# Feed-forward tail: the final down-projection tile split into two column halves, with its gating, residual add and store reworked

A Trainium2 kernel in raw Bass, reviewed for correctness before it was run.

## The reference

~~~python
import numpy as np
import jax
import jax.numpy as jnp
def _softmax(x, axis=-1):
    return jax.nn.softmax(x, axis=axis)
def _gelu(x):
    return jax.nn.gelu(x, approximate=True)
def _silu(x):
    return jax.nn.silu(x)
def _sigmoid(x):
    return jax.nn.sigmoid(x)
def _layernorm(x, axis=-1, eps=1e-05):
    m = jnp.mean(x, axis=axis, keepdims=True)
    v = jnp.var(x, axis=axis, keepdims=True)
    return (x - m) / jnp.sqrt(v + eps)
def _scatter_add(tgt, idx, src, axis=0):
    return tgt.at[idx].add(src)
def _segment_sum(src, seg, n):
    return jax.ops.segment_sum(src, seg, n)
kernel_name = 'mk_adaln_d1_jaxref_r4_19ba95'
def setup_inputs(seed: int=0):
    np.random.seed(seed)
    _w = jnp.asarray
    def _L0_attn_setup():
        import jax, jax.numpy as jnp
        import numpy as np
        from jax import lax
        D_MODEL = 512
        D_STATE = 128
        D_CONV = 4
        EXPAND = 2
        HEADDIM = 64
        NGROUPS = 1
        CHUNK = 64
        D_INNER = EXPAND * D_MODEL
        NHEADS = D_INNER // HEADDIM
        CONV_DIM = D_INNER + 2 * NGROUPS * D_STATE
        D_IN_PROJ = 2 * D_INNER + 2 * NGROUPS * D_STATE + NHEADS
        B_SZ = 1
        L_SEQ = 512
        def _segsum_exp(x):
            l = x.shape[-1]
            cs = jnp.cumsum(x, axis=-1)
            diff = cs[..., :, None] - cs[..., None, :]
            mask = jnp.tril(jnp.ones((l, l), dtype=bool))
            return jnp.exp(jnp.where(mask, diff, 0.0)) * mask
        def _ssd(X, A, B, C, block):
            b, l, h, p = X.shape
            c = l // block
            Xb = X.reshape(b, c, block, h, p)
            Ab = A.reshape(b, c, block, h).transpose(0, 3, 1, 2)
            Bb = B.reshape(b, c, block, -1)
            Cb = C.reshape(b, c, block, -1)
            A_cumsum = jnp.cumsum(Ab, axis=-1)
            L = _segsum_exp(Ab)
            Y_diag = jnp.einsum('bcln,bcsn,bhcls,bcshp->bclhp', Cb, Bb, L, Xb)
            decay_states = jnp.exp(A_cumsum[:, :, :, -1:] - A_cumsum)
            states = jnp.einsum('bcln,bhcl,bclhp->bchpn', Bb, decay_states, Xb)
            init = jnp.zeros_like(states[:, :1])
            states = jnp.concatenate([init, states], axis=1)
            chunk_sum = jnp.pad(A_cumsum[:, :, :, -1], ((0, 0), (0, 0), (1, 0)))
            decay_chunk = _segsum_exp(chunk_sum)
            new_states = jnp.einsum('bhzc,bchpn->bzhpn', decay_chunk, states)
            states, final_state = (new_states[:, :-1], new_states[:, -1])
            state_decay_out = jnp.exp(A_cumsum)
            Y_off = jnp.einsum('bcln,bchpn,bhcl->bclhp', Cb, states, state_decay_out)
            Y = (Y_diag + Y_off).reshape(b, l, h, p)
            return (Y, final_state)
        def _forward(u, W_in, W_conv, b_conv, dt_bias, A_log, Dp, norm_w, W_out):
            b, l, _ = u.shape
            zxbcdt = u @ W_in.T
            z = zxbcdt[..., :D_INNER]
            xBC = zxbcdt[..., D_INNER:D_INNER + CONV_DIM]
            dt_raw = zxbcdt[..., D_INNER + CONV_DIM:]
            dt = jax.nn.softplus(dt_raw + dt_bias)
            xBC_t = xBC.transpose(0, 2, 1)
            conv = lax.conv_general_dilated(xBC_t, W_conv, (1,), [(D_CONV - 1, 0)], dimension_numbers=('NCH', 'OIH', 'NCH'), feature_group_count=CONV_DIM)
            xBC = jax.nn.silu(conv + b_conv[None, :, None]).transpose(0, 2, 1)
            x = xBC[..., :D_INNER]
            Bm = xBC[..., D_INNER:D_INNER + NGROUPS * D_STATE]
            Cm = xBC[..., D_INNER + NGROUPS * D_STATE:]
            X = x.reshape(b, l, NHEADS, HEADDIM)
            A = -jnp.exp(A_log)
            Y, _ = _ssd(X, dt * A, Bm, Cm, CHUNK)
            y = Y + Dp[None, None, :, None] * X
            y = y.reshape(b, l, D_INNER)
            y = y * jax.nn.silu(z)
            y = y * lax.rsqrt(jnp.mean(y * y, axis=-1, keepdims=True) + 1e-05) * norm_w
            return y @ W_out.T
        key = jax.random.key(seed)
        ks = jax.random.split(key, 8)
        u = jax.random.normal(ks[0], (B_SZ, L_SEQ, D_MODEL), jnp.float32)
        W_in = jax.random.normal(ks[1], (D_IN_PROJ, D_MODEL), jnp.float32) * D_MODEL ** (-0.5)
        W_conv = jax.random.normal(ks[2], (CONV_DIM, 1, D_CONV), jnp.float32) * 0.2
        b_conv = jax.random.normal(ks[3], (CONV_DIM,), jnp.float32) * 0.02
        dt_bias = jax.random.normal(ks[4], (NHEADS,), jnp.float32) * 0.5 - 4.0
        A_log = jax.random.uniform(ks[5], (NHEADS,), jnp.float32, minval=0.0, maxval=2.0)
        Dp = jnp.ones((NHEADS,), jnp.float32)
        norm_w = jnp.ones((D_INNER,), jnp.float32)
        W_out = jax.random.normal(ks[6], (D_MODEL, D_INNER), jnp.float32) * D_INNER ** (-0.5)
        return {'u': u, 'W_in': W_in, 'W_conv': W_conv, 'b_conv': b_conv, 'dt_bias': dt_bias, 'A_log': A_log, 'Dp': Dp, 'norm_w': norm_w, 'W_out': W_out}
    _L0_attn_in = _L0_attn_setup()
    def _L0_ffn_setup():
        import jax, jax.numpy as jnp
        import numpy as np
        DIM = 512
        HID = 1408
        ZERO_POINT = 128.0
        def _qlinear(x, wq, scale):
            W = (wq.astype(jnp.float32) - ZERO_POINT) * scale[:, None]
            return jnp.einsum('bsd,hd->bsh', x, W)
        key = jax.random.key(seed)
        ks = jax.random.split(key, 7)
        B, S = (4, 512)
        sg = jax.random.uniform(ks[1], (HID,)) * (0.02 / np.sqrt(DIM)) + 0.0001
        su = jax.random.uniform(ks[3], (HID,)) * (0.02 / np.sqrt(DIM)) + 0.0001
        sd = jax.random.uniform(ks[5], (DIM,)) * (0.02 / np.sqrt(HID)) + 0.0001
        return {'x': jax.random.normal(ks[0], (B, S, DIM), dtype=jnp.float32), 'wq_gate': jax.random.randint(ks[2], (HID, DIM), 0, 64, dtype=jnp.int32), 's_gate': sg, 'wq_up': jax.random.randint(ks[4], (HID, DIM), 0, 64, dtype=jnp.int32), 's_up': su, 'wq_down': jax.random.randint(ks[6], (DIM, HID), 0, 64, dtype=jnp.int32), 's_down': sd}
    _L0_ffn_in = _L0_ffn_setup()
    _L0_c = _w((lambda *s: np.random.randn(*s).astype(np.float32) * 0.05)(2, 512))
    _L0_wmod = _w((lambda *s: np.random.randn(*s).astype(np.float32) * 0.05)(512, 6 * 512) * 512 ** (-0.5))
    _d = {'L0_attn_u': _L0_attn_in['u'], 'L0_attn_W_in': _L0_attn_in['W_in'], 'L0_attn_W_conv': _L0_attn_in['W_conv'], 'L0_attn_b_conv': _L0_attn_in['b_conv'], 'L0_attn_dt_bias': _L0_attn_in['dt_bias'], 'L0_attn_A_log': _L0_attn_in['A_log'], 'L0_attn_Dp': _L0_attn_in['Dp'], 'L0_attn_norm_w': _L0_attn_in['norm_w'], 'L0_attn_W_out': _L0_attn_in['W_out'], 'L0_ffn_wq_gate': _L0_ffn_in['wq_gate'], 'L0_ffn_s_gate': _L0_ffn_in['s_gate'], 'L0_ffn_wq_up': _L0_ffn_in['wq_up'], 'L0_ffn_s_up': _L0_ffn_in['s_up'], 'L0_ffn_wq_down': _L0_ffn_in['wq_down'], 'L0_ffn_s_down': _L0_ffn_in['s_down'], 'L0_c': _L0_c, 'L0_wmod': _L0_wmod}
    _x0 = _d['L0_attn_u']
    _d['L0_attn_u'] = jax.random.normal(jax.random.fold_in(jax.random.key(seed), 1), (2, 2048, 512), dtype=_x0.dtype)
    del _x0
    return _d
def reference(L0_attn_u, L0_attn_W_in, L0_attn_W_conv, L0_attn_b_conv, L0_attn_dt_bias, L0_attn_A_log, L0_attn_Dp, L0_attn_norm_w, L0_attn_W_out, L0_ffn_wq_gate, L0_ffn_s_gate, L0_ffn_wq_up, L0_ffn_s_up, L0_ffn_wq_down, L0_ffn_s_down, L0_c, L0_wmod):
    def _L0_attn_ref(u, W_in, W_conv, b_conv, dt_bias, A_log, Dp, norm_w, W_out):
        import jax, jax.numpy as jnp
        import numpy as np
        from jax import lax
        D_MODEL = 512
        D_STATE = 128
        D_CONV = 4
        EXPAND = 2
        HEADDIM = 64
        NGROUPS = 1
        CHUNK = 64
        D_INNER = EXPAND * D_MODEL
        NHEADS = D_INNER // HEADDIM
        CONV_DIM = D_INNER + 2 * NGROUPS * D_STATE
        D_IN_PROJ = 2 * D_INNER + 2 * NGROUPS * D_STATE + NHEADS
        B_SZ = 1
        L_SEQ = 512
        def _segsum_exp(x):
            l = x.shape[-1]
            cs = jnp.cumsum(x, axis=-1)
            diff = cs[..., :, None] - cs[..., None, :]
            mask = jnp.tril(jnp.ones((l, l), dtype=bool))
            return jnp.exp(jnp.where(mask, diff, 0.0)) * mask
        def _ssd(X, A, B, C, block):
            b, l, h, p = X.shape
            c = l // block
            Xb = X.reshape(b, c, block, h, p)
            Ab = A.reshape(b, c, block, h).transpose(0, 3, 1, 2)
            Bb = B.reshape(b, c, block, -1)
            Cb = C.reshape(b, c, block, -1)
            A_cumsum = jnp.cumsum(Ab, axis=-1)
            L = _segsum_exp(Ab)
            Y_diag = jnp.einsum('bcln,bcsn,bhcls,bcshp->bclhp', Cb, Bb, L, Xb)
            decay_states = jnp.exp(A_cumsum[:, :, :, -1:] - A_cumsum)
            states = jnp.einsum('bcln,bhcl,bclhp->bchpn', Bb, decay_states, Xb)
            init = jnp.zeros_like(states[:, :1])
            states = jnp.concatenate([init, states], axis=1)
            chunk_sum = jnp.pad(A_cumsum[:, :, :, -1], ((0, 0), (0, 0), (1, 0)))
            decay_chunk = _segsum_exp(chunk_sum)
            new_states = jnp.einsum('bhzc,bchpn->bzhpn', decay_chunk, states)
            states, final_state = (new_states[:, :-1], new_states[:, -1])
            state_decay_out = jnp.exp(A_cumsum)
            Y_off = jnp.einsum('bcln,bchpn,bhcl->bclhp', Cb, states, state_decay_out)
            Y = (Y_diag + Y_off).reshape(b, l, h, p)
            return (Y, final_state)
        def _forward(u, W_in, W_conv, b_conv, dt_bias, A_log, Dp, norm_w, W_out):
            b, l, _ = u.shape
            zxbcdt = u @ W_in.T
            z = zxbcdt[..., :D_INNER]
            xBC = zxbcdt[..., D_INNER:D_INNER + CONV_DIM]
            dt_raw = zxbcdt[..., D_INNER + CONV_DIM:]
            dt = jax.nn.softplus(dt_raw + dt_bias)
            xBC_t = xBC.transpose(0, 2, 1)
            conv = lax.conv_general_dilated(xBC_t, W_conv, (1,), [(D_CONV - 1, 0)], dimension_numbers=('NCH', 'OIH', 'NCH'), feature_group_count=CONV_DIM)
            xBC = jax.nn.silu(conv + b_conv[None, :, None]).transpose(0, 2, 1)
            x = xBC[..., :D_INNER]
            Bm = xBC[..., D_INNER:D_INNER + NGROUPS * D_STATE]
            Cm = xBC[..., D_INNER + NGROUPS * D_STATE:]
            X = x.reshape(b, l, NHEADS, HEADDIM)
            A = -jnp.exp(A_log)
            Y, _ = _ssd(X, dt * A, Bm, Cm, CHUNK)
            y = Y + Dp[None, None, :, None] * X
            y = y.reshape(b, l, D_INNER)
            y = y * jax.nn.silu(z)
            y = y * lax.rsqrt(jnp.mean(y * y, axis=-1, keepdims=True) + 1e-05) * norm_w
            return y @ W_out.T
        return _forward(u, W_in, W_conv, b_conv, dt_bias, A_log, Dp, norm_w, W_out)
    def _L0_ffn_ref(x, wq_gate, s_gate, wq_up, s_up, wq_down, s_down):
        import jax, jax.numpy as jnp
        import numpy as np
        DIM = 512
        HID = 1408
        ZERO_POINT = 128.0
        def _qlinear(x, wq, scale):
            W = (wq.astype(jnp.float32) - ZERO_POINT) * scale[:, None]
            return jnp.einsum('bsd,hd->bsh', x, W)
        gate = _qlinear(x, wq_gate, s_gate)
        gate = jax.nn.silu(gate)
        up = _qlinear(x, wq_up, s_up)
        return _qlinear(gate * up, wq_down, s_down)
    x = L0_attn_u
    mod = (_silu(L0_c) @ L0_wmod).reshape(L0_c.shape[0], 6, 1, -1)
    sa, ca, ga, sb, cb, gb = (mod[:, 0], mod[:, 1], mod[:, 2], mod[:, 3], mod[:, 4], mod[:, 5])
    ga = (2 * (ga >= 0) - 1) * jnp.maximum(jnp.abs(ga), 0.25)
    gb = (2 * (gb >= 0) - 1) * jnp.maximum(jnp.abs(gb), 0.25)
    h = _layernorm(x, axis=-1) * (1 + ca) + sa
    x = x + ga * _L0_attn_ref(h, L0_attn_W_in, L0_attn_W_conv, L0_attn_b_conv, L0_attn_dt_bias, L0_attn_A_log, L0_attn_Dp, L0_attn_norm_w, L0_attn_W_out)
    h = _layernorm(x, axis=-1) * (1 + cb) + sb
    x = x + gb * _L0_ffn_ref(h, L0_ffn_wq_gate, L0_ffn_s_gate, L0_ffn_wq_up, L0_ffn_s_up, L0_ffn_wq_down, L0_ffn_s_down)
    return x
_drawn_inputs = setup_inputs
def setup_inputs(seed=0):
    import zlib
    import numpy as np
    out = dict(_drawn_inputs(seed))
    spreads = {'L0_attn_Dp': (1.0, 0.578), 'L0_attn_norm_w': (1.0, 0.2)}
    factors = {'L0_ffn_s_gate': 8.0, 'L0_ffn_s_up': 8.0, 'L0_ffn_s_down': 8.0}
    for name, (base, spread) in spreads.items():
        noise = np.random.default_rng([zlib.crc32(name.encode()), seed]).standard_normal(out[name].shape)
        drawn = base * np.exp(spread * noise) if base else spread * noise
        out[name] = jnp.asarray(drawn.astype(out[name].dtype))
    for name, factor in factors.items():
        out[name] = (out[name] * factor).astype(out[name].dtype)
    return out
~~~

## The kernel before

This version passed the check below.

Parts that the change does not touch are left out, as marked.

~~~python
from contextlib import ExitStack
import concourse.bass as bass
from concourse import mybir
F32 = mybir.dt.float32
FR = mybir.dt.float32r
I32 = mybir.dt.int32
ALU = mybir.AluOpType
ACT = mybir.ActivationFunctionType
AX_X = mybir.AxisListType.X
P = 128
EPS = 1e-5
FLOOR = 0.25
ZERO_POINT = 128.0
EXACT_SQUARE = 4096.0 ** 2
def count(n, per, c):
    return n * per + c
def before(n):
    return n - 1
def after(n):
    return n + 1
def wait(eng, sem, n, per, c):
    v = count(n, per, c)
# ... lines 23 to 35 left out
class Setup:
    ROWS = 3
    GROUP = 32
    def __init__(self, nc, T, A, sem):
        self.nc, self.T, self.A = nc, T, A
        KD = T.D // P
# ... lines 42 to 76 left out
    def load_params(self, act):
        T, A = self.T, self.A
# ... lines 79 to 88 left out
    def sync(self, sp, load_x):
        nc, T, A = self.nc, self.T, self.A
        KF = len(self.wo_stage)
# ... lines 92 to 116 left out
        for k in range(KF):
            if k in (2, 3):
                sp.wait_ge(self.win_low, k + 2)
            elif k == 5:
                sp.wait_ge(self.win_low, len(self.stage))
            sp.dma_start(self.wo_stage[k], T.woutT[k * P:(k + 1) * P, :]).then_inc(self.wout_in, 16)
        sp.dma_start(A.Wo[:], T.woutT[KF * P:, :].rearrange("(k p) n -> p k n", p=P)).then_inc(self.wout_in, 16)
# ... lines 124 to 146 left out
    def low(self, dve, i):
        A = self.A
# ... lines 149 to 172 left out
    def read_gate_row(self, act, b):
        act.wait_ge(self.rows_done, b + 1)
        self.nc.scalar.activation(self.T.gate_row[b][:], self.A.psum[5 + b][:], ACT.Copy).then_inc(self.rows_read, 1)
    def wout_hi(self, act):
        A = self.A
        act.wait_ge(self.wout_in, 16 * (len(self.wo_stage) + 1))
        for k, w in enumerate(self.wo_stage):
            self.nc.scalar.activation(A.Wohi[:, k, :], w, ACT.Identity, scale=A.normw[:, k:k + 1]) \
                .then_inc(self.wout_high, 1)
    def wout_scale(self, act):
        A, KF = self.A, len(self.wo_stage)
# ... lines 184 to 202 left out
    def vector(self, dve, stats, norm, split_h):
        stats()
        dve.wait_ge(self.const_step, 6)
        self.nc.vector.tensor_reduce(self.A.pick[:], self.A.ident[:].rearrange("p (k j) -> p j k", j=self.GROUP)[:, 0:2, :],
                                     AX_X, ALU.add).then_inc(self.pick_done, 1)
        norm()
        self.vectors(dve, 0)
# ... lines 210 to 224 left out
    def gate(self, dve, s):
# ... lines 226 to 229 left out
        dve.wait_ge(self.gate_step, 4 * i + 1)
        nc.vector.tensor_scalar(t[:], t[:], -1.0, None, ALU.add).then_inc(self.gate_step, 1)
        dve.wait_ge(self.gate_step, 4 * i + 2)
        nc.vector.tensor_tensor(g[:], self.cols[s], t[:], ALU.mult).then_inc(self.gate_step, 1)
# ... lines 234 to 240 left out
    def scale_gate(self, dve):
        T, A = self.T, self.A
        self.nc.vector.tensor_tensor(T.gate2c[:], T.gate2c[:], A.sdown.unsqueeze(2).broadcast_to([P, T.D // P, 2]),
                                     ALU.mult).then_inc(self.gate_step, 1)
    def tensor(self, pe, transpose_ln):
        pe.wait_ge(self.silu_c_done, 1)
        self.section(pe, 0)
# ... lines 248 to 253 left out
    def section(self, pe, s):
        KD = self.T.D // P
# ... lines 256 to 264 left out
    def turn_cols(self, pe, s):
        A = self.A
# ... lines 267 to 269 left out
        elif s:
            pe.wait_ge(self.cols_read, min(s, 2) if s < 3 else s - 1)
        if s == 0:
            pe.wait_ge(self.pick_done, 1)
# ... lines 274 to 277 left out
    def turn_params(self, pe):
        T, A = self.T, self.A
# ... lines 280 to 286 left out
    def gate_rows(self, pe):
        A = self.A
# ... lines 289 to 295 left out
def mixer_stage(nc, T, A, ff, ctx):
    D, DI, H, HD = T.D, T.DI, T.H, T.HD
    KD, KI = D // P, DI // P
    KF = KI - 1
    MX = T.CD // P
    SC, NC = T.SC, T.SC // P
    N = 2 * T.S // SC
    HH = H // 2
    W = HH * HD
    SP_STEPS = 17
    T_USES, A_USES = 12, 18
    X0 = DI + H
    ZQ = T.ZQ
    Z = DI - ZQ
    sem = lambda name: ctx.enter_context(nc.semaphore(name))
# ... lines 311 to 338 left out
    PARTS = ((0, 0), (0, 1), (1, 0))
    A_ORDER = [("zdt", 0), ("zdt", 1)] + [("m", m) for m in range(9)] + [("out", 0)] + \
              [("m", m) for m in range(9, MX)] + [("z", j) for j in range(4)] + [("out", 1)]
    T_ORDER = [("x", 0, 0), ("x", 0, 1), ("x", 0, 2), ("x", 1, 0), ("x", 1, 1), ("x", 1, 2),
# ... lines 343 to 382 left out
    block = ctx.enter_context(nc.Block())
    def turns(prologue, first, turn):
        prologue()
        first()
# ... lines 387 to 390 left out
    NWQ = T.wq.shape[0] // P
    EXTRA = (6, 11)
# ... lines 393 to 410 left out
    def _(sp):
# ... lines 412 to 433 left out
        def load_resid(u, b, c):
# ... lines 435 to 438 left out
            if u == 0 and c == 0:
                sp.wait_ge(setup.wout_low, KF)
            sp.dma_start(A.xr[:], rows(x_d, 1 - b, u, c)).then_inc(resid_in, 16)
        def store_x1(u, b, c):
            wait(sp, out_step, u, 2 * NC, 2 * (c + 1))
            sp.dma_start(rows(x1_d, 1 - b, u, c), A.xr[:]).then_inc(x1_out[c], 16)
        def turn(n, b):
            u = before(n)
# ... lines 447 to 491 left out
    def _(pool):
# ... lines 493 to 523 left out
        def residual(n, u, b, c):
            a_wait(pool, a_emptied, n, ("out", c), 1)
            nc.gpsimd.tensor_tensor(A.ob[:], A.ob[:], T.gate_row[1 - b][:], ALU.mult).then_inc(out_step, 1)
            wait(pool, out_step, u, 2 * NC, 2 * c + 1)
            wait(pool, resid_in, u, NC * 16, (c + 1) * 16)
            nc.gpsimd.tensor_tensor(A.xr[:], A.ob[:], A.xr[:], ALU.add).then_inc(out_step, 1)
        def turn(n, b):
            u = before(n)
# ... lines 532 to 545 left out
    def _(act):
        def evac_ln(n, b, turn_n):
            for j in range(2):
# ... lines 549 to 551 left out
                for q in range(2):
                    k = 2 * j + q
                    last = nc.scalar.activation(h32[:, k, :], ps[:, q * SC:(q + 1) * SC], ACT.Identity,
                                                bias=T.modc[:, 2 * (n == N), k, b:b + 1],
                                                scale=T.modc[:, 2 * (n == N) + 1, k, b:b + 1])
                last.then_inc(t_emptied, 1)
        def widen(n, s):
            wait(act, wq_in, wq_chunk(n, s), 16, 16)
# ... lines 560 to 577 left out
        def evac_tile(n, b, m):
# ... lines 579 to 581 left out
            wait(act, tail_step, n, 2, 0)
            wait_for(act, yoff_done, yoff_count(before(n), 0) if n else 0)
            nc.scalar.activation(A.raw[:, m, 3:3 + SC], ps[:, 0:SC], ACT.Copy)
            nc.scalar.activation(A.xc[b][:, m, :], ps[:, 0:SC], ACT.Identity, bias=A.bconv[:, m:m + 1],
# ... lines 586 to 641 left out
        def exp_decay(u, c, f):
# ... lines 643 to 646 left out
            for h in range(HH):
                o = c * H + f * HH + h
                last = nc.scalar.activation(x[:, h, :], x[:, h, :], ACT.Relu, bias=A.s3[:, o:o + 1], scale=-1.0)
            last.then_inc(diff_done, 1)
            wait(act, diff_done, u, 2 * NC, 2 * c + f + 1)
            nc.scalar.activation(x, x, ACT.Exp, scale=-1.0).then_inc(decay_done, 1)
# ... lines 653 to 659 left out
        def scale_out(n, u, c):
            ps = a_wait(act, a_filled, n, ("out", c), 1)
            wait(act, rs_step, u, 2 * NC, 2 * c + 2)
            wait(act, out_step, u, 2 * NC, 2 * c)
            nc.scalar.activation(A.ob[:], ps[:], ACT.Identity, scale=A.rs[:, c:c + 1]).then_inc(a_emptied, 1)
        def first():
            n, b = 0, 0
            setup.exp_A(act)
# ... lines 668 to 831 left out
    def _(dve):
# ... lines 833 to 855 left out
        def conv(n, b, m, j):
# ... lines 857 to 863 left out
            nc.vector.scalar_tensor_tensor(A.xc[b][:, m, :], A.raw[:, m, j:j + SC], A.wconv[:, m, j:j + 1],
                                           A.xc[b][:, m, :], ALU.mult, ALU.add).then_inc(done, 1)
        def tails(n, b):
            if n == N - 1:
# ... lines 868 to 969 left out
        def read_ydiag(n, u, c, f):
            wait(dve, ydiag_done, u, 2 * NC, 2 * c + f + 1)
            wait(dve, XD_done, u, NC, c + 1)
            nc.vector.tensor_tensor(A.XD[:, f * W:(f + 1) * W], ydiag_bank(n, f)[:, 0:W], A.XD[:, f * W:(f + 1) * W],
                                    ALU.add).then_inc(ydiag_read, 1)
        def gate(n, u, b, c):
            wait(dve, ydiag_read, u, 2 * NC, 2 * c + 2)
# ... lines 977 to 979 left out
            else:
                y = A.yt
                wait_for(dve, yoff_read, yoff_count(u, 2 * c + 2))
                nc.vector.tensor_tensor(A.yt[:], A.yt[:], A.XD[:], ALU.add).then_inc(y_summed, 1)
                wait_for(dve, y_summed, summed_count(u, c + 1))
            a_wait(dve, a_emptied, u, ("z", 2 * c + 1), 1)
# ... lines 986 to 989 left out
        def read_state(u, b, c, f):
# ... lines 991 to 996 left out
            else:
                wait_for(dve, S_step, S_count(u, 4 * c + 2))
                nc.vector.tensor_tensor(s, state[:, 0:W], s, ALU.add).then_inc(S_step, 1)
        def low_g(n, u, c, f):
            wait(dve, ghi_done, u, 2 * NC, 2 * c + f + 1)
# ... lines 1002 to 1014 left out
        def prologue():
            setup.vector(dve, lambda: [stats(0, c) for c in range(NC)], lambda: [norm(0, -1, c) for c in range(NC)],
                         lambda: [split_h(0, -1, c) for c in range(NC)])
        def first():
            n, b = 0, 0
            dve.wait_ge(setup.row_in, 16 * setup.ROWS)
# ... lines 1021 to 1264 left out
    def _(pe):
# ... lines 1266 to 1329 left out
        def transpose_x(n, u, b, c):
            s = slice(c * P, (c + 1) * P)
            for f in range(2):
                wait(pe, silu_done, u, MX, 4 * f + 4)
                ps = t_wait(pe, t_emptied, n, ("x", c, f), -(n != N))
                for q in range(4):
                    mm = nc.tensor.transpose(ps[:, q * P:(q + 1) * P], A.xc[1 - b][:, 4 * f + q, s], A.ident[:])
                mm.then_inc(t_filled, 1)
        def transpose_B(n, u, b, c):
            s = slice(c * P, (c + 1) * P)
            wait(pe, silu_done, u, MX, MX - 1)
            ps = t_wait(pe, t_emptied, n, ("x", c, 2), -(n != N))
            nc.tensor.transpose(ps[:, 0:P], A.xc[1 - b][:, MX - 2, s], A.ident[:]).then_inc(t_filled, 1)
        def y_off(u, b, c, f):
            if fresh(u, c):
                return
            s = slice(c * P, (c + 1) * P)
            wait(pe, silu_done, u, MX, MX)
            wait_for(pe, yoff_read, yoff_count(u, 2 * c + f))
            if c:
                wait_for(pe, S_step, S_count(u, 4 * c))
            else:
                wait_for(pe, S_step, S_count(before(u), 0))
            nc.tensor.matmul(yoff[:, 0:W], A.xc[1 - b][:, MX - 1, s], A.S[1 - b][:, f * W:(f + 1) * W],
                             start=True, stop=True).then_inc(yoff_done, 1)
        def y_diag(n, u, c, f):
            wait(pe, M_done, u, 2 * NC, 2 * c + f + 1)
            t_wait(pe, t_emptied, n, ("x", c, f), 1)
            ps = ydiag_bank(n, f)
            if u == 0 and c == 0 and f == 0:
                pe.wait_ge(setup.gate_step, 8)
                pe.wait_ge(setup.rows_read, 2)
            if ps is state:
                wait_for(pe, S_step, S_count(u, 4 * c))
            else:
                wait(pe, ydiag_read, u, 2 * NC, 2 * c + f)
            for h in range(HH):
# ... lines 1367 to 1370 left out
        def states(n, u, c, f):
# ... lines 1372 to 1375 left out
            if f:
                wait_for(pe, S_step, S_count(u, 4 * c + 3))
            else:
                wait(pe, ydiag_read, u, 2 * NC, 2 * c + 2)
                wait_for(pe, S_step, S_count(u, 4 * c))
            nc.tensor.matmul(state[:, 0:W], A.Btok[:], A.X[:, f * W:(f + 1) * W],
                             start=True, stop=True).then_inc(state_done, 1)
        def transpose_g(n, u, c, f):
# ... lines 1384 to 1386 left out
            elif f == 0:
                ps = t_wait(pe, t_emptied, n, ("g", c, 0), 0)
            else:
                ps = tps[0]
                wait(pe, glo_done, u, 2 * NC, 2 * c + 1)
            for q in range(4):
                k = 4 * f + q
                mm = nc.tensor.transpose(ps[:, q * P:(q + 1) * P], A.yt[:, k * P:(k + 1) * P], A.ident[:])
            mm.then_inc(t_filled, 1)
        def project_out(n, u, c):
# ... lines 1397 to 1402 left out
            elif c == 0:
                wait_for(pe, S_step, S_count(u, 4))
                ps = state
            else:
                ps = a_wait(pe, a_emptied, n, ("out", c), 0)
            halves = (range(0, 4), range(4, KF))
            for f in range(2):
                wait(pe, ghi_done, u, 2 * NC, 2 * c + f + 1)
                for w in range(2):
                    for k in halves[f]:
                        nc.tensor.matmul(ps[:], A.gThi[:, k, :], Wo[w][:, k, :], start=(k == 0 and w == 0), stop=False)
            for f in range(2):
                wait(pe, glo_done, u, 2 * NC, 2 * c + f + 1)
                for k in halves[f]:
                    nc.tensor.matmul(ps[:], A.gTlo[:, k, :], A.Wohi[:, k, :], start=False, stop=False)
            t_wait(pe, t_emptied, n, ("g", c, 1), 1)
            for k in range(KI - KF):
                mm = nc.tensor.matmul(ps[:], A.gT[:, k, :], A.Wo[:, k, :], start=False, stop=(k == KI - KF - 1))
            mm.then_inc(a_filled, 1)
        def first():
            n, b = 0, 0
            project_zdt(n, 0)
# ... lines 1425 to 1445 left out
            setup.turn_cols(pe, 4)
            pe.wait_ge(setup.win_low, len(setup.stage))
            project_z(n, 0)
            setup.turn_cols(pe, 5)
# ... lines 1450 to 1522 left out
        def drain(project):
# ... lines 1524 to 1559 left out
            project(0, 10)
        turns(lambda: setup.tensor(pe, lambda: transpose_ln(0, -1)), first, turn)
        ff.tensor(pe, drain, lambda: wait(pe, a_emptied, N, A_USES, 0))
class FeedForward:
    TURNS = [(0, 0, 256), (0, 256, 256)] + \
            [(b, t, 512) for t in range(0, 2048, 512) for b in (1, 0) if (b, t) != (0, 0)]
    HID_GROUPS = ((0, 1), (1, 3), (3, 7), (7, 11))
    DOWN_GROUPS = ((0, 5), (5, 11))
    def __init__(self, nc, T, B, sem):
        self.nc, self.T, self.B = nc, T, B
        self.KD, self.KH = T.D // P, T.HID // P
        self.N = len(self.TURNS)
        self.NC = [size // P for _, _, size in self.TURNS]
        self.first = [sum(self.NC[:t]) for t in range(self.N + 1)]
        self.uses = [[sum(n > c for n in self.NC[:t]) for c in range(4)] for t in range(self.N + 1)]
        self.resid_in = sem("ff_resid_in")
        self.x_in, self.out_sent = ([sem(f"{s}{c}") for c in range(4)] for s in ("ff_x_in", "ff_out_sent"))
        self.t_filled, self.t_emptied = sem("ff_t_filled"), sem("ff_t_emptied")
        self.gate_done, self.up_done, self.down_done, self.gate_read, self.hid_step = (
            sem(s) for s in ("gate_done", "up_done", "down_done", "gate_read", "hid_step"))
        self.stats_step, self.rstd_step, self.normed, self.split, self.down_read, self.summed = (
            sem(s) for s in ("ff_stats_step", "ff_rstd_step", "ff_normed", "ff_split", "down_read", "summed"))
        self.flag_step, self.flag_turned = sem("flag_step"), sem("flag_turned")
        self.rows_spread, self.rows_done, self.rows_read = sem("ff_rows_spread"), sem("ff_rows_done"), sem("ff_rows_read")
        self.hid_w_in = [sem(f"hid_w_in{g}") for g in range(len(self.HID_GROUPS))]
        self.down_w_in = [sem(f"down_w_in{g}") for g in range(len(self.DOWN_GROUPS))]
        bank = B.psum
        self.gates, self.ups = (bank[0], bank[1]), (bank[3], bank[4])
        self.row_banks, self.tps, self.downs = (bank[1], bank[4]), (bank[2], bank[5]), (bank[6], bank[7])
        self.flag_bank = bank[4]
    def h(self, t, part, k):
        return (self.B.first_h[part][:, k, :] if t == 0 else
                (self.B.hThi, self.B.hTlo)[part][:, k, 0:self.TURNS[t][2]])
    def hidden_tile(self, t, part, m):
        B, KH = self.B, self.KH
        if t == 0:
            return B.hidhi[:, :, :].rearrange("p m s -> p (m s)")[:, (part * KH + m) * 256:(part * KH + m + 1) * 256]
        return (B.hidhi, B.hidlo)[part][:, m, 0:self.TURNS[t][2]]
    def rows_of(self, tensor, t, c):
        b, start, _ = self.TURNS[t]
        return tensor[b][start + c * P:start + (c + 1) * P, :]
    def load_weights(self, sp):
        T, B = self.T, self.B
        w_rows = T.wf.shape[0] // 3
        w_flat = [T.wf[j * w_rows:(j + 1) * w_rows, :].rearrange("a b -> (a b)") for j in range(3)]
        wg_d, wu_d = (w.rearrange("(k p n) -> p k n", p=P, n=T.HID) for w in w_flat[0:2])
        wd_d = w_flat[2].rearrange("(k p n) -> p k n", p=P, n=T.D)
        for g, (m0, m1) in enumerate(self.HID_GROUPS):
            s = slice(m0 * P, m1 * P)
            for w, src in ((B.Wg, wg_d), (B.Wu, wu_d)):
                sp.dma_start(w[:, :, s].bitcast(F32), src[:, :, s]).then_inc(self.hid_w_in[g], 16)
        for g, (m0, m1) in enumerate(self.DOWN_GROUPS):
            sp.dma_start(B.Wd[:, m0:m1, :].bitcast(F32), wd_d[:, m0:m1, :]).then_inc(self.down_w_in[g], 16)
    def load_x(self, sp, t):
        for c in range(self.NC[t]):
            wait(sp, self.t_filled, t - 2, self.KD, self.KD)
            sp.dma_start(self.B.xl[c][:], self.rows_of(self.T.x1, t, c)).then_inc(self.x_in[c], 16)
    def sync(self, sp):
        B, T = self.B, self.T
        for t in range(self.N):
            if 0 < t < self.N - 1:
                self.load_x(sp, t + 1)
            for c in range(self.NC[t]):
                wait(sp, self.out_sent[c], self.uses[t][c], 16, 0)
                sp.dma_start(B.xr[c][:], self.rows_of(T.x1, t, c)).then_inc(self.resid_in, 16)
            for c in range(self.NC[t]):
                wait(sp, self.summed, self.first[t] + c, 1, 1)
                sp.dma_start(self.rows_of(T.out, t, c), B.xr[c][:]).then_inc(self.out_sent[c], 16)
        for c in range(4):
            wait(sp, self.out_sent[c], self.uses[self.N][c], 16, 0)
    def norm_base(self, t):
        return self.first[t] - self.NC[0]
    def rstd(self, pool, t):
        nc, B = self.nc, self.B
        for c in range(self.NC[t]):
            q = self.norm_base(t) + c
            wait(pool, self.stats_step, q, 2, 2)
            if t > 1:
                wait(pool, self.normed, self.norm_base(t), 1, 0)
            nc.gpsimd.tensor_scalar(B.rstd[:, c:c + 1], B.mv[c][:, 1:2], 1.0, EPS, ALU.mult, ALU.add) \
                .then_inc(self.rstd_step, 1)
            wait(pool, self.rstd_step, q, 2, 1)
            nc.gpsimd.tensor_tensor(B.rstd[:, c:c + 1], B.rstd[:, c:c + 1], self.T.neg_half[:], ALU.pow) \
                .then_inc(self.rstd_step, 1)
    def gpsimd(self, pool):
        nc, B = self.nc, self.B
        for t in range(self.N):
            if 0 < t < self.N - 1:
                self.rstd(pool, t + 1)
            for c in range(self.NC[t]):
                wait(pool, self.down_read, self.first[t] + c, 1, 1)
                wait(pool, self.resid_in, self.first[t + 1], 16, 0)
                nc.gpsimd.tensor_tensor(B.xr[c][:], B.ob[c % 2][:], B.xr[c][:], ALU.add).then_inc(self.summed, 1)
    def silu_gate(self, act, t, m):
        B, q, size = self.B, self.KH * t + m, self.TURNS[t][2]
        wait(act, self.gate_done, q, 1, 1)
        wait(act, self.hid_step, q - 2, 3, 1)
        self.nc.scalar.activation(B.sg[m % 2][:, 0:size], self.gates[m % 2][:, 0:size], ACT.Silu,
                                  scale=self.T.sgate[:, m:m + 1]).then_inc(self.gate_read, 1)
    def evac_ln(self, act, t, tiles):
        T, B, KD = self.T, self.B, self.KD
        b, _, size = self.TURNS[t]
        for k in tiles:
            wait(act, self.t_filled, t - 1, KD, k + 1)
            if k == 0:
                wait(act, self.split, t - 1, 2 * KD, 0)
            self.nc.scalar.activation(B.h32[:, k, 0:size], self.tps[k % 2][:, 0:size], ACT.Identity,
                                      bias=T.modc[:, 2, k, b:b + 1], scale=T.modc[:, 3, k, b:b + 1]) \
                .then_inc(self.t_emptied, 1)
    def scalar(self, act):
        KD = self.KD
        self.evac_ln(act, 1, range(KD))
        for t in range(1, self.N):
            for m in range(self.KH):
                self.silu_gate(act, t, m)
                if t < self.N - 1 and m in self.ln_at(t):
                    self.evac_ln(act, t + 1, self.ln_at(t)[m])
    def ln_at(self, t):
        return {7: range(0, self.KD // 2), 8: range(self.KD // 2, self.KD)}
    def stats(self, dve, t, c):
        nc, B = self.nc, self.B
        q = self.norm_base(t) + c
        wait(dve, self.x_in[c], self.uses[t][c] - (c < self.NC[0]), 16, 16)
        if t > 1:
            wait(dve, self.rstd_step, self.norm_base(t), 2, 0)
            wait(dve, self.normed, self.norm_base(t), 1, 0)
        wait(dve, self.stats_step, self.norm_base(t), 2, 0)
        nc.vector.bn_stats(B.bst[c], B.xl[c][:]).then_inc(self.stats_step, 1)
        wait(dve, self.stats_step, q, 2, 1)
        nc.vector.bn_aggr(B.mv[c], B.bst[c]).then_inc(self.stats_step, 1)
    def norm(self, dve, t, c):
        B = self.B
# ... lines 1692 to 1694 left out
    def split_h(self, dve, t):
        nc, B, KD, size = self.nc, self.B, self.KD, self.TURNS[t][2]
        for k in range(KD):
            wait(dve, self.t_emptied, t - 1, KD, k + 1)
            if k == 0:
                wait(dve, self.up_done, t, self.KH, 0)
                wait(dve, self.split, t - 1, 2 * KD, 0)
            h32, hi, lo = B.h32[:, k, 0:size], self.h(t, 0, k), self.h(t, 1, k)
            nc.vector.tensor_copy(hi, h32).then_inc(self.split, 1)
            wait(dve, self.split, t - 1, 2 * KD, 2 * k + 1)
            nc.vector.tensor_tensor(lo, h32, hi.bitcast(F32), ALU.subtract).then_inc(self.split, 1)
    def hidden(self, dve, t, m):
        nc, B, q, size = self.nc, self.B, self.KH * t + m, self.TURNS[t][2]
        hi, lo, hid = self.hidden_tile(t, 0, m), self.hidden_tile(t, 1, m), B.hid[m % 2][:, 0:size]
        if t == 0 and m == 0:
            dve.wait_ge(self.rows_done, 2)
        wait(dve, self.gate_read, q, 1, 1)
        wait(dve, self.up_done, q, 1, 1)
        wait(dve, self.hid_step, q - 1, 3, 0)
        if m == 0:
            wait(dve, self.down_done, self.first[t], 1, 0)
        nc.vector.scalar_tensor_tensor(hid, self.ups[m % 2][:, 0:size], self.T.sup[:, m:m + 1], B.sg[m % 2][:, 0:size],
                                       ALU.mult, ALU.mult).then_inc(self.hid_step, 1)
        wait(dve, self.hid_step, q, 3, 1)
        nc.vector.tensor_copy(hi, hid).then_inc(self.hid_step, 1)
        wait(dve, self.hid_step, q, 3, 2)
        nc.vector.tensor_tensor(lo, hid, hi.bitcast(F32), ALU.subtract).then_inc(self.hid_step, 1)
    def vector_flag(self, dve):
        nc, B = self.nc, self.B
        dve.wait_ge(self.flag_turned, 1)
        nc.vector.tensor_reduce(B.top1[:], self.flag_bank[0:1, 3 * P:4 * P], AX_X, ALU.max).then_inc(self.flag_step, 1)
        dve.wait_ge(self.flag_step, 1)
        nc.vector.tensor_scalar(B.flag[:], B.top1[:], EXACT_SQUARE, None, ALU.is_gt).then_inc(self.flag_step, 1)
    def vector_spread(self, dve):
        for b in range(2):
            spread_gate(self.nc, dve, self.B.hid[b][:].rearrange("p (k j) -> p k j", k=self.KD),
                        self.T.gate2c[:, :, b], self.rows_spread)
    def read_rows(self, dve):
        for b in range(2):
            dve.wait_ge(self.rows_done, b + 1)
            self.nc.vector.tensor_copy(self.B.gate_row[b][:], self.row_banks[b][:]).then_inc(self.rows_read, 1)
    def read_down(self, dve, t, c):
        B = self.B
        wait(dve, self.down_done, self.first[t] + c, 1, 1)
        wait(dve, self.summed, self.first[t] + c, 1, -1)
        self.nc.vector.tensor_tensor(B.ob[c % 2][:], self.downs[c % 2][:], B.gate_row[self.TURNS[t][0]][:], ALU.mult) \
            .then_inc(self.down_read, 1)
    def vector(self, dve):
        self.read_down(dve, 0, 0)
        self.split_h(dve, 1)
        self.read_down(dve, 0, 1)
        for t in range(1, self.N):
            more = t < self.N - 1
            for m in range(self.KH):
                self.hidden(dve, t, m)
                if more and 1 <= m <= self.NC[t + 1]:
                    self.stats(dve, t + 1, m - 1)
                    if m == self.NC[t + 1]:
                        for c in range(self.NC[t + 1]):
                            self.norm(dve, t + 1, c)
            if more:
                self.split_h(dve, t + 1)
            for c in range(self.NC[t]):
                self.read_down(dve, t, c)
    def turn_flag(self, pe):
        self.nc.tensor.transpose(self.flag_bank[0:1, 3 * P:4 * P], self.T.wtop[:], self.B.ident[:]) \
            .then_inc(self.flag_turned, 1)
    def rows(self, pe):
        nc, B = self.nc, self.B
        for b in range(2):
            pe.wait_ge(self.rows_spread, b + 1)
            for k in range(self.KD):
                mm = nc.tensor.matmul(self.row_banks[b][:, k * P:(k + 1) * P], B.hid[b][:, k * P:(k + 1) * P], B.ident[:],
                                      start=True, stop=True)
            mm.then_inc(self.rows_done, 1)
    def transpose_ln(self, pe, t, tiles):
        nc, B = self.nc, self.B
        for k in tiles:
            wait(pe, self.t_emptied, t - 1, self.KD, k - 1)
            if k == 0:
                wait(pe, self.normed, self.norm_base(t) + self.NC[t], 1, 0)
            for c in range(self.NC[t]):
                mm = nc.tensor.transpose(self.tps[k % 2][:, c * P:(c + 1) * P], B.xl[c][:, k * P:(k + 1) * P], B.ident[:])
            mm.then_inc(self.t_filled, 1)
    def tensor(self, pe, drain, last_bank_free):
        pe.wait_ge(self.flag_step, 2)
        wide = pe.value_load(self.B.flag[0:1, 0:1], min_val=0, max_val=1)
        with pe.If(wide == 0):
            self.program(pe, FR, drain, last_bank_free)
        with pe.Else():
            self.program(pe, F32, drain, last_bank_free)
    def program(self, pe, dt, drain, last_bank_free):
        nc, B, KD, KH = self.nc, self.B, self.KD, self.KH
        def product(ps, W, t, m):
            for k in range(KD):
                for a in range(2):
                    mm = nc.tensor.matmul(ps[:, 0:self.TURNS[t][2]], W[:, k, m * P:(m + 1) * P].bitcast(dt),
                                          self.h(t, a, k).bitcast(dt),
                                          start=(k == 0 and a == 0), stop=(k == KD - 1 and a == 1))
            return mm
        def project(t, m):
            q = KH * t + m
            if t == 0:
                for g, (m0, m1) in enumerate(self.HID_GROUPS):
                    if m == m0:
                        pe.wait_ge(self.hid_w_in[g], 32)
                if m == 1:
                    pe.wait_ge(self.rows_read, 2)
            elif m == 0:
                wait(pe, self.split, t - 1, 2 * KD, 2 * KD)
            wait(pe, self.gate_read, q, 1, -1)
            product(self.gates[m % 2], B.Wg, t, m).then_inc(self.gate_done, 1)
            wait(pe, self.hid_step, q - 2, 3, 1)
            product(self.ups[m % 2], B.Wu, t, m).then_inc(self.up_done, 1)
        def down(t, c):
            wait(pe, self.down_read, self.first[t] + c, 1, -1)
            s = slice(c * P, (c + 1) * P)
            for m in range(KH):
                if c == 0:
                    wait(pe, self.hid_step, KH * t + m, 3, 3)
                for a in range(2):
                    mm = nc.tensor.matmul(self.downs[c % 2][:], self.hidden_tile(t, a, m)[:, s].bitcast(dt),
                                          B.Wd[:, m, :].bitcast(dt), start=(m == 0 and a == 0), stop=(m == KH - 1 and a == 1))
            mm.then_inc(self.down_done, 1)
        drain(project)
        self.transpose_ln(pe, 1, range(0, 2))
        for g in range(len(self.DOWN_GROUPS)):
            pe.wait_ge(self.down_w_in[g], 16)
        down(0, 0)
        self.transpose_ln(pe, 1, range(2, KD))
        last_bank_free()
        down(0, 1)
        for t in range(1, self.N):
            for m in range(KH):
                project(t, m)
                if t < self.N - 1 and m in self.ln_at(t):
                    self.transpose_ln(pe, t + 1, self.ln_at(t)[m])
            for c in range(self.NC[t]):
                down(t, c)
def adaln_block(nc, T):
    T.D, T.DI, T.CD, T.H, T.HD, T.S, T.HID = 512, 1024, 1280, 16, 64, 2048, 1408
    T.NIN = T.DI + T.CD + T.H
    T.SC, T.SC2 = 256, 512
    T.ZQ = 256
    KD, KI, MX, KH = T.D // P, T.DI // P, T.CD // P, T.HID // P
    NC = T.SC // P
    T.x1 = nc.dram_tensor("x1_scratch", [2, T.S, T.D], F32, kind="Internal").ap()
    T.wf = nc.dram_tensor("widened_scratch", list(T.wq.shape), F32, kind="Internal").ap()
    T.cs_d = nc.dram_tensor("sums_scratch", [NC, T.H, P], F32, kind="Internal").ap()
    with ExitStack() as outer:
        def sb(ctx, name, shape, dt=F32):
            return ctx.enter_context(nc.sbuf_tensor(name, shape, dt))
        psum = [outer.enter_context(nc.psum_tensor(f"bank{i}", [P, 512], F32)) for i in range(8)]
        T.modc = sb(outer, "modc", [P, 4, KD, 2])
        T.neg_half = sb(outer, "neg_half", [P, 1])
        T.gate2c, T.wtop = sb(outer, "gate2_cols", [P, KD, 2]), sb(outer, "wtop", [P, 1])
        T.params = sb(outer, "params", [P, MX + KI + 2 * KH + KD])
        T.sgate, T.sup = T.params[:, MX + KI:MX + KI + KH], T.params[:, MX + KI + KH:MX + KI + 2 * KH]
        ident = sb(outer, "ident", [P, P])
        B_bst, B_mv = sb(outer, "ff_bn_stats", [P, 6 * 4]), sb(outer, "ff_mean_var", [P, 2 * 4])
        B_rstd, B_top1 = sb(outer, "ff_rstd", [P, 4]), sb(outer, "top1", [1, 1])
        B_flag = sb(outer, "wide_flag", [1, 1], I32)
        T.gate_row = [sb(outer, f"gate_row{b}", [P, T.D]) for b in range(2)]
        with ExitStack() as ctx:
            A = Tensors()
# ... lines 1860 to 1867 left out
            KF = KI - 1
# ... lines 1869 to 1871 left out
            A.wconv, A.bconv = sb(ctx, "wconv", [P, MX, 4]), T.params[:, 0:MX]
            A.normw, A.sdown = T.params[:, MX:MX + KI], T.params[:, MX + KI + 2 * KH:MX + KI + 2 * KH + KD]
            A.gate1c = sb(ctx, "gate1_cols", [P, KD, 2])
            A.gtmp = [sb(ctx, f"gate_sign{i}", [P, KD, 2]) for i in range(2)]
            A.wsq = sb(ctx, "wq_squares", [P, T.wq.shape[0] // P])
            A.dtb, A.negA, A.Drow = sb(ctx, "dt_bias", [P, T.H]), sb(ctx, "negA", [P, T.H]), sb(ctx, "Drow", [P, T.H])
            A.xr = sb(ctx, "x_resid", [P, T.D])
            A.ob = sb(ctx, "branch", [P, T.D])
            A.bst = [sb(ctx, f"bn_stats{c}", [P, 6]) for c in range(NC)]
            A.mv = [sb(ctx, f"mean_var{c}", [P, 2]) for c in range(NC)]
# ... lines 1882 to 1901 left out
        with ExitStack() as ctx:
            B = Tensors()
            NC2 = T.SC2 // P
            B.psum, B.ident = psum, ident
            B.Wg, B.Wu = sb(ctx, "W_gate", [P, KD, T.HID], FR), sb(ctx, "W_up", [P, KD, T.HID], FR)
            B.Wd = sb(ctx, "W_down", [P, KH, T.D], FR)
            B.sg = [sb(ctx, f"silu_gate{j}", [P, T.SC2]) for j in range(2)]
            B.hid = [sb(ctx, f"hidden{j}", [P, T.SC2]) for j in range(2)]
            B.gate_row = [sb(ctx, f"gate2_row{b}", [P, T.D]) for b in range(2)]
            B.hidhi = sb(ctx, "hidden_high", [P, KH, T.SC2], FR)
            B.xl = [sb(ctx, f"ff_x_tile{c}", [P, T.D]) for c in range(2)]
            B.hidlo = sb(ctx, "hidden_low", [P, KH, T.SC2], FR)
            B.xl += [sb(ctx, f"ff_x_tile{c}", [P, T.D]) for c in range(2, NC2)]
            B.ob = [sb(ctx, f"ff_branch{c}", [P, T.D]) for c in range(2)]
            B.xr = [sb(ctx, f"ff_x_resid{c}", [P, T.D]) for c in range(NC2)]
            B.h32 = sb(ctx, "ff_h", [P, KD, T.SC2])
            B.hThi, B.hTlo = sb(ctx, "ff_h_high", [P, KD, T.SC2], FR), sb(ctx, "ff_h_low", [P, KD, T.SC2], FR)
# ... lines 1919 to 1922 left out
        with ExitStack() as ctx:
            ff = FeedForward(nc, T, B, lambda name: ctx.enter_context(nc.semaphore(name)))
            mixer_stage(nc, T, A, ff, ctx)
def kernel(**inputs):
# ... lines 1927 to 1931 left out
    def put(name, a):
        a = np.ascontiguousarray(a)
        arrays[name] = a
        return nc.dram_tensor(name, a.shape, mybir.dt.from_np(a.dtype), kind="ExternalInput").ap()
    T = Tensors()
# ... lines 1937 to 1955 left out
    T.out = nc.dram_tensor("out", inputs["L0_attn_u"].shape, F32, kind="ExternalOutput").ap()
# ... lines 1957 to 1960 left out
~~~

## The change

The last down-projection tile of the feed-forward stage sits at the end of the kernel with nothing left to overlap it. The change cuts that tile into two 256-column pieces accumulated in alternate PSUM banks, so the first half is gated, added to the residual and stored while TensorE computes the second. For this tile VectorE also performs the residual add, which saves the hop to GpSimd. All other tiles keep their previous path, because `pieces` returns one full-width slice for them.

~~~diff
--- before.py
+++ after.py
@@ -1622,12 +1622,18 @@
             for c in range(self.NC[t]):
                 wait(sp, self.out_sent[c], self.uses[t][c], 16, 0)
                 sp.dma_start(B.xr[c][:], self.rows_of(T.x1, t, c)).then_inc(self.resid_in, 16)
             for c in range(self.NC[t]):
-                wait(sp, self.summed, self.first[t] + c, 1, 1)
-                sp.dma_start(self.rows_of(T.out, t, c), B.xr[c][:]).then_inc(self.out_sent[c], 16)
+                for h, s in enumerate(self.pieces(t, c)):
+                    wait(sp, self.summed, self.first[t] + c, 1, h + 1)
+                    sp.dma_start(self.rows_of(T.out, t, c)[:, s], B.xr[c][:, s]).then_inc(self.out_sent[c], 16)
         for c in range(4):
-            wait(sp, self.out_sent[c], self.uses[self.N][c], 16, 0)
+            wait(sp, self.out_sent[c], self.uses[self.N][c] + len(self.pieces(self.N - 1, c)) - 1, 16, 0)
+    def last(self, t, c):
+        return t == self.N - 1 and c == self.NC[t] - 1
+    def pieces(self, t, c):
+        D = self.T.D
+        return (slice(0, D // 2), slice(D // 2, D)) if self.last(t, c) else (slice(0, D),)
     def norm_base(self, t):
         return self.first[t] - self.NC[0]
     def rstd(self, pool, t):
         nc, B = self.nc, self.B
@@ -1646,8 +1652,10 @@
         for t in range(self.N):
             if 0 < t < self.N - 1:
                 self.rstd(pool, t + 1)
             for c in range(self.NC[t]):
+                if self.last(t, c):
+                    continue
                 wait(pool, self.down_read, self.first[t] + c, 1, 1)
                 wait(pool, self.resid_in, self.first[t + 1], 16, 0)
                 nc.gpsimd.tensor_tensor(B.xr[c][:], B.ob[c % 2][:], B.xr[c][:], ALU.add).then_inc(self.summed, 1)
     def silu_gate(self, act, t, m):
@@ -1734,12 +1742,18 @@
             dve.wait_ge(self.rows_done, b + 1)
             self.nc.vector.tensor_copy(self.B.gate_row[b][:], self.row_banks[b][:]).then_inc(self.rows_read, 1)
     def read_down(self, dve, t, c):
         B = self.B
-        wait(dve, self.down_done, self.first[t] + c, 1, 1)
-        wait(dve, self.summed, self.first[t] + c, 1, -1)
-        self.nc.vector.tensor_tensor(B.ob[c % 2][:], self.downs[c % 2][:], B.gate_row[self.TURNS[t][0]][:], ALU.mult) \
-            .then_inc(self.down_read, 1)
+        for h, s in enumerate(self.pieces(t, c)):
+            wait(dve, self.down_done, self.first[t] + c, 1, h + 1)
+            wait(dve, self.summed, self.first[t] + c, 1, -1)
+            self.nc.vector.tensor_tensor(B.ob[c % 2][:, s], self.downs[(c + h) % 2][:, s],
+                                         B.gate_row[self.TURNS[t][0]][:, s], ALU.mult).then_inc(self.down_read, 1)
+            if self.last(t, c):
+                wait(dve, self.down_read, self.first[t] + c, 1, h + 1)
+                wait(dve, self.resid_in, self.first[t + 1], 16, 0)
+                self.nc.vector.tensor_tensor(B.xr[c][:, s], B.ob[c % 2][:, s], B.xr[c][:, s], ALU.add) \
+                    .then_inc(self.summed, 1)
     def vector(self, dve):
         self.read_down(dve, 0, 0)
         self.split_h(dve, 1)
         self.read_down(dve, 0, 1)
@@ -1808,15 +1822,19 @@
             product(self.ups[m % 2], B.Wu, t, m).then_inc(self.up_done, 1)
         def down(t, c):
             wait(pe, self.down_read, self.first[t] + c, 1, -1)
             s = slice(c * P, (c + 1) * P)
-            for m in range(KH):
-                if c == 0:
-                    wait(pe, self.hid_step, KH * t + m, 3, 3)
-                for a in range(2):
-                    mm = nc.tensor.matmul(self.downs[c % 2][:], self.hidden_tile(t, a, m)[:, s].bitcast(dt),
-                                          B.Wd[:, m, :].bitcast(dt), start=(m == 0 and a == 0), stop=(m == KH - 1 and a == 1))
-            mm.then_inc(self.down_done, 1)
+            for h, d in enumerate(self.pieces(t, c)):
+                if h:
+                    wait(pe, self.down_read, self.first[t] + c, 1, 0)
+                for m in range(KH):
+                    if c == 0:
+                        wait(pe, self.hid_step, KH * t + m, 3, 3)
+                    for a in range(2):
+                        mm = nc.tensor.matmul(self.downs[(c + h) % 2][:, d], self.hidden_tile(t, a, m)[:, s].bitcast(dt),
+                                              B.Wd[:, m, d].bitcast(dt), start=(m == 0 and a == 0),
+                                              stop=(m == KH - 1 and a == 1))
+                mm.then_inc(self.down_done, 1)
         drain(project)
         self.transpose_ln(pe, 1, range(0, 2))
         for g in range(len(self.DOWN_GROUPS)):
             pe.wait_ge(self.down_w_in[g], 16)
~~~

## The check

The check is the build for the chip, then a run in the instruction-level simulator with its race detector on. The run must end, and the outputs must be finite and agree with the reference within bounds. The ways it can end:

A. it passes
B. a data race: two accesses to the same memory (SBUF, PSUM or DRAM) that nothing orders, a PSUM bank conflict among them
C. a semaphore race: a wait that different increments can meet, or an increment or clear that is not ordered with a wait and can change what the wait sees
D. deadlock or hang: instructions wait on each other for ever, whether the build finds the cycle, the simulator stops, or the run times out
E. NaN or inf turns up in an output or on the way
F. wrong values: finite, but they differ from the reference by more than the check allows
G. a read of memory that was never written or still holds another tile's data, or an access out of bounds
H. the build refuses the kernel: no space, an operand or instruction that the hardware rules do not allow, or a check of the builder such as low-precision accumulation
I. the chip stops the program with an error

## The review, before the run

**Numbers.** There are nine turns, `NC = [2,2,4,4,4,4,4,4,4]` and `first[8] = 28`. Only tile (8,3), global index 31, is split.

**PSUM banks: safe.**
- PE and DVE both use `downs[(c + h) % 2]`, so half 0 is in `downs[1]` and half 1 in `downs[0]`.
- Half 0 waits for `down_read` >= 30, so tile 29 has been read out of `downs[1]`.
- Half 1 waits `wait(pe, self.down_read, self.first[t] + c, 1, 0)`, which is 31, so tile 30 has been read out of `downs[0]`.
- Each half has its own start and stop in a separate bank, so neither group clears the other's bits. DVE reads only the columns that were written.

**`down_done` and `down_read`: safe.** Only PE increments `down_done`; it ends at 33, and DVE waits for 32 and 33. Only DVE increments `down_read`, and its self-waits before the adds are 32 and 33. Pool's last wait on it is 31.

**`resid_in`: safe.** DVE waits for 32 * 16 = 512, which is every residual load.

**`out_sent[3]`: safe.** Six earlier stores plus two halves give 128. The final wait is (7 + 2 - 1) * 16 = 128. Columns 0 to 2 are unchanged.

**`ob[1]`: safe.** The last Pool reader is tile 29, and DVE waits for `summed` >= 30 before overwriting it. Half 0 sees that value before DVE has added anything to `summed`.

**Shapes, dtypes, numerics: safe.** Slices of `Wd`, `gate_row`, `xr` and `out` are all [128, 256]. FR matmuls of 256 columns already occur in turn 1. The arithmetic is the same per element. The two stores read disjoint halves of `xr[3]`.

**Deadlock: none found.** PE half 1 needs only DVE's read of tile 30. DVE half 1 needs only PE.

**`summed`: the least trusted place.** It used to have one incrementing engine, Pool, in tile order. Now Pool gives 31 increments (tiles 0 to 30), and DVE gives two through the new add ending in `.then_inc(self.summed, 1)`.

A count short of the total on a semaphore with two producers identifies a tile only if no unordered increment of the other producer can stand in for that tile's. DVE's only wait on Pool is `wait(dve, self.summed, self.first[t] + c, 1, -1)`, which is 31 - 1 = 30. That proves Pool finished tile 29 and says nothing about tile 30.

Pool's tile 30 add waits for `down_read` >= 31, which DVE raises just before it moves on to tile 31. From then on, these two run unordered:
- Pool: `xr[2] += ob[0]`, then an increment of `summed`.
- DVE: tile 31 half 0 multiply, add into `xr[3]`, then an increment of `summed`.

Starting from `summed` = 30, either one can produce 31. SP's wait for tile 30 is `wait(sp, self.summed, self.first[t] + c, 1, h + 1)` = 31. If DVE's increment comes first, SP stores `xr[2]` while Pool has yet to add to it. SP's wait for 32 can likewise be met by Pool's 30 plus both DVE halves.

No other path closes this. PE's half 0 waits for `down_read` >= 30 and half 1 for 31, both raised by DVE. The `resid_in` wait concerns loads only. DVE's second pass through the loop again asks `summed` for only 30.

In practice Pool probably wins. Half 0 needs 22 matmuls of 256 columns, about 2.3 µs even at the warm clock, against roughly one multiply plus one Pool add. The output may therefore be correct in the simulated timing. That is luck of duration, not order, and the race detector is on. The fault shows first as an ambiguous semaphore; the unordered access to `xr[2]` is its consequence. Waiting for `summed` >= 31 before DVE's first increment, or giving DVE its own semaphore, would close it.

Chances: A 11%, B 11%, C 72%, D 2%, E 0.5%, F 1.5%, G 0.5%, H 1%, I 0.5%.

Forecast: C

## The result

The version failed with a semaphore race.

~~~text
SemaphoreRace: DVE (I-10595) increments semaphore 121:summed from 31 to 32 and is not ordered after SP (I-825)'s wait for it >= 31, which can be met by Pool (I-1688) (incremented it to 31) and also by this update: on hardware the wait may pass after either.
~~~

## The repair

A later version passed the same check. Against the failing version:

~~~diff
--- before.py
+++ after.py
@@ -1573,18 +1573,19 @@
         self.first = [sum(self.NC[:t]) for t in range(self.N + 1)]
         self.uses = [[sum(n > c for n in self.NC[:t]) for c in range(4)] for t in range(self.N + 1)]
         self.resid_in = sem("ff_resid_in")
         self.x_in, self.out_sent = ([sem(f"{s}{c}") for c in range(4)] for s in ("ff_x_in", "ff_out_sent"))
         self.t_filled, self.t_emptied = sem("ff_t_filled"), sem("ff_t_emptied")
         self.gate_done, self.up_done, self.down_done, self.gate_read, self.hid_step = (
             sem(s) for s in ("gate_done", "up_done", "down_done", "gate_read", "hid_step"))
         self.stats_step, self.rstd_step, self.normed, self.split, self.down_read, self.summed = (
             sem(s) for s in ("ff_stats_step", "ff_rstd_step", "ff_normed", "ff_split", "down_read", "summed"))
+        self.last_summed = sem("last_summed")
         self.flag_step, self.flag_turned = sem("flag_step"), sem("flag_turned")
         self.rows_spread, self.rows_done, self.rows_read = sem("ff_rows_spread"), sem("ff_rows_done"), sem("ff_rows_read")
         self.hid_w_in = [sem(f"hid_w_in{g}") for g in range(len(self.HID_GROUPS))]
         self.down_w_in = [sem(f"down_w_in{g}") for g in range(len(self.DOWN_GROUPS))]
         bank = B.psum
         self.gates, self.ups = (bank[0], bank[1]), (bank[3], bank[4])
         self.row_banks, self.tps, self.downs = (bank[1], bank[4]), (bank[2], bank[5]), (bank[6], bank[7])
         self.flag_bank = bank[4]
     def h(self, t, part, k):
@@ -1618,19 +1619,22 @@
         B, T = self.B, self.T
         for t in range(self.N):
             if 0 < t < self.N - 1:
                 self.load_x(sp, t + 1)
             for c in range(self.NC[t]):
                 wait(sp, self.out_sent[c], self.uses[t][c], 16, 0)
                 sp.dma_start(B.xr[c][:], self.rows_of(T.x1, t, c)).then_inc(self.resid_in, 16)
             for c in range(self.NC[t]):
                 for h, s in enumerate(self.pieces(t, c)):
-                    wait(sp, self.summed, self.first[t] + c, 1, h + 1)
+                    if self.last(t, c):
+                        sp.wait_ge(self.last_summed, h + 1)
+                    else:
+                        wait(sp, self.summed, self.first[t] + c, 1, 1)
                     sp.dma_start(self.rows_of(T.out, t, c)[:, s], B.xr[c][:, s]).then_inc(self.out_sent[c], 16)
         for c in range(4):
             wait(sp, self.out_sent[c], self.uses[self.N][c] + len(self.pieces(self.N - 1, c)) - 1, 16, 0)
     def last(self, t, c):
         return t == self.N - 1 and c == self.NC[t] - 1
     def pieces(self, t, c):
         D = self.T.D
         return (slice(0, D // 2), slice(D // 2, D)) if self.last(t, c) else (slice(0, D),)
     def norm_base(self, t):
@@ -1746,19 +1750,19 @@
         for h, s in enumerate(self.pieces(t, c)):
             wait(dve, self.down_done, self.first[t] + c, 1, h + 1)
             wait(dve, self.summed, self.first[t] + c, 1, -1)
             self.nc.vector.tensor_tensor(B.ob[c % 2][:, s], self.downs[(c + h) % 2][:, s],
                                          B.gate_row[self.TURNS[t][0]][:, s], ALU.mult).then_inc(self.down_read, 1)
             if self.last(t, c):
                 wait(dve, self.down_read, self.first[t] + c, 1, h + 1)
                 wait(dve, self.resid_in, self.first[t + 1], 16, 0)
                 self.nc.vector.tensor_tensor(B.xr[c][:, s], B.ob[c % 2][:, s], B.xr[c][:, s], ALU.add) \
-                    .then_inc(self.summed, 1)
+                    .then_inc(self.last_summed, 1)
     def vector(self, dve):
         self.read_down(dve, 0, 0)
         self.split_h(dve, 1)
         self.read_down(dve, 0, 1)
         for t in range(1, self.N):
             more = t < self.N - 1
             for m in range(self.KH):
                 self.hidden(dve, t, m)
                 if more and 1 <= m <= self.NC[t + 1]:
~~~

## Which parts matter

Each of these was run through the same check:

- only the part of the repair at lines 1582 to 1582 (from `self.flag_step, self.flag_turned = sem("flag_step"), sem("flag_turned"`) of the failing version: failed with a semaphore race, as before
- the repair without its part at lines 1627 to 1627 (from `wait(sp, self.summed, self.first[t] + c, 1, h + 1)`) of the failing version: deadlocked ("DeadlockException: Deadlock detected! / simulate(): machine quiescent with 5 timeline(s) still parked — deadlock: /   core 0 I-23837: parked on SemWait { wait: SyncWait { sync_type: semaphore, id: 97, ant_name: Some("barrier_Pool_Activation_PE_DVE_SP_release"), wait_mode: sem_ge_imm, wait_value: Some(1), wait_reg: None }, receive_overhead_ns: 4 }")
- the repair without its part at lines 1755 to 1755 (from `.then_inc(self.summed, 1)`) of the failing version: failed with a semaphore race, as before

## Why

**The lines.** Before the change, only Pool incremented `summed`, once per tile in tile order. A count of 31 therefore meant that tiles 0 to 30 were finished. The change makes Pool skip the last tile with `if self.last(t, c): continue`. It gives that tile's two adds to VectorE, which ends each with `.then_inc(self.summed, 1)`. The semaphore now has two producers.

**The arithmetic.** `TURNS` gives `NC = [2,2,4,4,4,4,4,4,4]`, so `first[8]` is 28, the tile (8,2) is number 30 and the tile (8,3) is number 31. Pool makes 31 increments, for tiles 0 to 30. VectorE makes two, for the halves of tile 31.

SP's store of tile 30 waits with `wait(sp, self.summed, self.first[t] + c, 1, h + 1)`, which is 30 + 1 = 31. This is SP's only wait on `summed` for 31, so it is the wait that the tool calls I-825. Pool's 31st increment (I-1688) is tile 30's add. VectorE's first increment, 31 to 32 (I-10595), is half 0 of tile 31.

VectorE's one wait on Pool here is `wait(dve, self.summed, self.first[t] + c, 1, -1)`, which is 30. It proves that tile 29 is added and says nothing about tile 30. Pool's tile-30 add waits for `down_read` at 31, which VectorE raises before it goes on to tile 31. After that the two adds have no order between them. From 30, either of them can produce 31, and either can release SP's store of `xr[2]`. In the simulated run Pool came first, and the detector reported the other possible order.

Only the wait for 31 endangers data. To reach 32, at least one VectorE add must have happened, and that first add is half 0. To reach 33, every add must have happened.

**The repair.** A new semaphore, `last_summed`, takes the two VectorE increments, and SP waits on it with `sp.wait_ge(self.last_summed, h + 1)` for the last tile. Every other tile keeps `wait(sp, self.summed, self.first[t] + c, 1, 1)`. Each of these two semaphores has one producer working in program order, so 31 on `summed` can only be Pool's tile 30. This orders SP's store of `xr[2]` after Pool's tile-30 add and does not merely silence the check; the Pool add and the VectorE adds stay unordered with each other, but no count now mixes them. The stores, slices and banks are unchanged.

**The runs of parts.**
- The declaration alone still races, as it must, because nothing uses it.
- Without the new increment target, VectorE still increments `summed`, and the same kind of race is reported.
- Without the new SP wait, the run deadlocks. In code order, SP waits for `summed` at 32 before the first half-store of the last tile. Pool's loop ends after its 31st increment, and VectorE's two adds now raise `last_summed`. No 32nd increment exists, so SP never gets past that wait. The printed text shows one timeline parked on a barrier of Pool, Activation, PE, DVE and SP. That this is the barrier at the end of the block, and that SP is the engine holding it back, is inferred from the counts.

So the changed increment and the changed wait are both needed.

**Not settled.** No run shows wrong output from the failing version. It is also open whether the detector would accept a smaller fix: VectorE waiting for `summed` at 31 before its first add while sharing the semaphore (not run).

## On a chip

It could do harm on a chip: if VectorE's half-0 add finished before Pool's tile-30 add, SP could store `xr[2]` without some or all of the feed-forward branch, giving finite wrong rows and no error. This rests on the code's waits and on the Trainium skill's "Trainium Architecture — The Big Picture", which says that engines run in parallel and synchronise only through semaphores. How often that order would occur is shown by nothing here; in the simulator Pool came first.

## The review in hindsight

The review was right, in both cause and letter. The deciding step was to work out the only VectorE wait on Pool: "which is 31 - 1 = 30. That proves Pool finished tile 29 and says nothing about tile 30." It then matched this against SP's wait for 31 and found two increments that could meet it. The tool's message names those engines and the wait for 31.

It also kept timing apart from order. It estimated that Pool would win in the simulation, which is what happened, and still forecast the race because the detector was on.

Two small points are loose. It says that SP's wait for 32 "can likewise be met by Pool's 30 plus both DVE halves". That is true, but the word "likewise" suggests equal danger. By then half 0 of `xr[3]` has been added, so that wait releases nothing too early. Of its two proposed fixes, only the separate semaphore is backed by a run. Waiting for `summed` at 31 was stated to "close it" without being tried.

## What to carry to other kernels

When a change moves some of the work to another engine, list every semaphore that the moved instructions increment and check whether each still has one producer and, if not, whether an increment of one producer can meet a wait that counts on another's. Work out the wait values around the handover: a wait left over from guarding a two-slot buffer proves the tile before the previous one, not the previous one. When a count is moved to its own semaphore, change the increment and its waiters together; here either change without the other failed.
